# A change to a kernel

A Trainium2 kernel in raw Bass. Each change is traced through the code before it is run; then its result is given, and at the end why.

## The inputs

From the reference program:

~~~python
kernel_name = 'mk_sandwich_d2_jaxref_r8_2efd0b'
~~~

The reference program's inputs, by name, type and shape:

~~~text
L0_attn_x: float32 [8, 256, 128]
L0_attn_Wq: float32 [128, 128]
L0_attn_bq: float32 [128]
L0_attn_Wk: float32 [128, 128]
L0_attn_bk: float32 [128]
L0_attn_Wv: float32 [128, 128]
L0_attn_bv: float32 [128]
L0_attn_Wo: float32 [128, 128]
L0_attn_bo: float32 [128]
L0_attn_J_attn: float32 [16, 8, 8]
L0_attn_lambda_attn: float32 []
L0_ffn_wg: float32 [64, 128]
L0_ffn_shared_w1: float32 [768, 128]
L0_ffn_shared_w2: float32 [128, 384]
L0_ffn_expert_w1: float32 [64, 768, 128]
L0_ffn_expert_w2: float32 [64, 128, 384]
L1_attn_ln_g: float32 [128]
L1_attn_ln_b: float32 [128]
L1_attn_sq_w: float32 [128, 128]
L1_attn_sq_b: float32 [128]
L1_attn_srw_w: float32 [128, 128]
L1_attn_srw_b: float32 [128]
L1_attn_res_scale: float32 [1]
L1_attn_in_proj_w: float32 [128, 512]
L1_attn_conv_w: float32 [256, 4]
L1_attn_conv_b: float32 [256]
L1_attn_x_proj_w: float32 [256, 40]
L1_attn_dt_w: float32 [8, 256]
L1_attn_dt_b: float32 [256]
L1_attn_A_log: float32 [256, 16]
L1_attn_D: float32 [256]
L1_attn_out_proj_w: float32 [256, 128]
L1_ffn_router_w: float32 [128, 8]
L1_ffn_up_w: float32 [7, 128, 512]
L1_ffn_gate_w: float32 [7, 128, 512]
L1_ffn_down_w: float32 [7, 512, 128]
L1_ffn_shared_up_w: float32 [128, 512]
L1_ffn_shared_gate_w: float32 [128, 512]
L1_ffn_shared_down_w: float32 [512, 128]
~~~

## The kernel

This version passes the check below. Parts that the changes do not touch are left out, as marked.

~~~python
from contextlib import ExitStack, contextmanager
import concourse.bass as bass
from concourse import mybir
F32 = mybir.dt.float32
BF16 = mybir.dt.bfloat16
I32 = mybir.dt.int32
ALU = mybir.AluOpType
ACT = mybir.ActivationFunctionType
AX = mybir.AxisListType
P = 128
NB, S, E = 8, 256, 128
TOK = NB * S
NT = TOK // P
TPB = S // P
CH = 512
NCH = TOK // CH
# ... lines 17 to 21 left out
    def sem(name):
        taken.append(nc.alloc_semaphore(prefix + name))
        return taken[-1]
# ... lines 25 to 28 left out
    def __init__(self, eng, sem, passes=None):
        self.eng, self.sem, self.n, self.passes = eng, sem, 0, passes
# ... lines 31 to 38 left out
    def then(self, ins):
        self(ins)
        self.wait()
# ... lines 42 to 72 left out
        at = slice(c * TPC, (c + 1) * TPC)
# ... lines 74 to 96 left out
def attention(nc, io, X, ident, results):
    with ExitStack() as ctx:
        def sb(name, shape, dt=F32):
            return ctx.enter_context(nc.sbuf_tensor(name, shape, dt))
        def psum(name, shape, dt=F32):
            return ctx.enter_context(nc.psum_tensor(name, shape, dt))
        sem = ctx.enter_context(semaphores(nc, "a_"))
# ... lines 104 to 220 left out
            def one(b, s):
                for hh in range(2):
                    u = 2 * b + hh
                    if not isinstance(u, int) or u + 3 < UNITS:
                        stack(b + 1 + hh, 1 - hh, (s + 1 + hh) % 2)
                    if not isinstance(u, int) or u + 1 < UNITS:
                        max_row(u + 1, 1 - hh, (2 * s + hh + 1) % SLOTS)
                    if hh == 0 and (not isinstance(b, int) or b + 2 < NB):
                        bounce_out(b + 2, s)
                for n in range(per_batch):
                    sp.dma_start(cleared_rows[bass.ds(per_batch * b + n, 1)].rearrange("n p x -> (n p) x"), zero[:]
                                 ).then_inc(cleared, 16)
# ... lines 233 to 301 left out
            def one(b, s):
                for hh in range(2):
                    u = 2 * b + hh
                    first = isinstance(u, int) and u == 0
                    for h in range(HU):
                        act.wait_ge(cols_psum, u * HU + h + 1)
                        if not first:
                            act.wait_ge(pv_done, 2 * u - 1 + h // 4)
                        act.activation(PT[:, h], ps2[h % 2][:], ACT.Exp).then_inc(exp_ready, 1)
                        if h == 3 and not first:
                            evacuate(u - 1, 1 - hh)
                        if h == 7 and hh == 0 and not (isinstance(b, int) and b == 0):
                            transposed(b - 1)
# ... lines 315 to 365 left out
            def one(b, s):
                for hh in range(2):
                    u = 2 * b + hh
                    fixed = isinstance(u, int)
                    step.n = first + u * 3
                    for h in range(HU):
                        if not fixed or u + 2 < UNITS:
                            maxima(u + 2, hh, h)
                        if h == 0 and (not fixed or u + 1 < UNITS):
                            split_max(u + 1, 1 - hh)
                        if h == 6 and hh == 1 and (not fixed or b > 0):
                            project(b - 1)
                        if h == 5 and (not fixed or u > 0):
                            normalise(u - 1, 1 - hh)
# ... lines 380 to 475 left out
            def one(b, s, turn):
                for hh in range(2):
                    u, q = 2 * b + hh, 2 * s + hh
                    fixed = isinstance(u, int)
                    pe.wait_ge(max_rows[q], 16 * PARTS * (turn + 1))
                    pe.wait_ge(vb_ready, b + 1)
                    for h in range(HU):
                        by_columns(u, q, h)
                        if not fixed or u + 2 < UNITS:
                            by_rows(u + 2, (q + 2) % SLOTS, turn + s, h)
                        if h == 0 and (not fixed or u + 1 < UNITS):
                            if hh == 0 and (not fixed or b > 1):
                                pe.wait_ge(y_ready, b - 1)
                            if hh == 1 and (not fixed or b > 0):
                                pe.wait_ge(oT_ready, b)
                            max_transposed(u + 1, 1 - hh)
                        if h == 1 and (not fixed or u > 0):
                            pv(u - 1, 1 - hh, s if hh else 1 - s, 1)
                        if h == 4 and hh == 1 and (not fixed or b > 0):
                            if not fixed or u + 1 < UNITS:
                                pe.wait_ge(maxT_ready, u + 2)
                            project(b - 1)
                        if h == 4 and (not fixed or u > 0):
                            to_rows(u - 1, 1 - hh)
                        if h == 5:
                            pv(u, hh, s, 0)
                        if h == 6 and hh == 0 and (not fixed or b > 0):
                            pe.wait_ge(maxT_ready, u + 2)
                            o_transposed(b - 1)
# ... lines 505 to 515 left out
NE, TOPK, CAP, FF = 64, 8, 160, 384
FT = FF // P
GE = 4
NG = NE // GE
# ... lines 520 to 529 left out
def load_group(eng, io, g, W1, W2, loaded):
    eng.dma_start(W1[:], io["w1T"][bass.ds(g, 1)].rearrange("g h e f -> (g h) e f")).then_inc(loaded, 16)
    eng.dma_start(W2[:], io["w2T"][bass.ds(g, 1)].rearrange("g p e j h -> (g p) e j h")).then_inc(loaded, 16)
def route(nc, io, X, ident, rows, slots, tab, ST, W1, W2):
    with ExitStack() as ctx:
        def sb(name, shape, dt=F32):
            return ctx.enter_context(nc.sbuf_tensor("r_" + name, shape, dt))
        def psum(name, shape, dt=F32):
            return ctx.enter_context(nc.psum_tensor("r_" + name, shape, dt))
        sem = ctx.enter_context(semaphores(nc, "r_"))
# ... lines 540 to 547 left out
        one = sb("one", [P, 1])
# ... lines 549 to 552 left out
        early = sb("early", [P, CAP])
# ... lines 554 to 573 left out
        weights_ready, rows_out = sem("weights_ready"), sem("rows_out")
        up_psum, silu_ready, gated, down_psum, down_read = (
            sem("up_psum"), sem("silu_ready"), sem("gated"), sem("down_psum"), sem("down_read"))
# ... lines 577 to 580 left out
        def _(sp):
# ... lines 582 to 588 left out
            sp.dma_start(out[:, :, 0:E], Hn[:]).then_inc(rows_out, 16)
            sp.wait_ge(weights_ready, 1)
            sp.dma_start(out[:, :, E:ROWW], Wt[:]).then_inc(rows_out, 16)
# ... lines 592 to 595 left out
            sp.wait_ge(rows_out, 32)
# ... lines 597 to 599 left out
        def _(pool):
# ... lines 601 to 606 left out
            for n in range(NCH * FT):
# ... lines 608 to 611 left out
                pool.tensor_tensor(act_in[:, c % 2, j, :], silu[:, n % 2], linear[:, n % 2], ALU.mult
                                   ).then_inc(gated, 1)
            pool.wait_ge(picked, 1)
            step.then(pool.tensor_tensor(Wt[:], G[:], M[:], ALU.mult))
            pool.tensor_tensor(Wt[:], Wt[:], per_row(small[:, 2], NE), ALU.mult).then_inc(weights_ready, 1)
        @block.scalar
        def _(act):
            for c in range(NCH):
                act.wait_ge(hT_psum, c + 1)
                act.activation(hT[:, c * CH:(c + 1) * CH], pt[c % 2][:], ACT.Copy).then_inc(hT_ready, 1)
            act.wait_ge(centred, 1)
            act.activation(R[:], G[:], ACT.Exp).then_inc(exp_ready, 1)
            for c in range(NCH):
                for j in range(FT):
                    n = c * FT + j
                    act.wait_ge(up_psum, n + 1)
                    if n > 1:
                        act.wait_ge(gated, n - 1)
                    act.activation(silu[:, n % 2], pairs[n % 2][0][:], ACT.Silu)
                    act.activation(linear[:, n % 2], pairs[n % 2][1][:], ACT.Copy).then_inc(silu_ready, 1)
                act.wait_ge(down_psum, c + 1)
                act.activation(ST[:, c * CH:(c + 1) * CH], pd[:], ACT.Copy).then_inc(down_read, 1)
        @block.vector
        def _(dve):
# ... lines 636 to 660 left out
            v.tensor_tensor(key[:].rearrange("p j h e -> p h j e"), C[:].rearrange("p (h j) e -> p h j e", h=2),
                            M[:].rearrange("p (h j) e -> p h j e", h=2), ALU.mult).then_inc(key_ready, 1)
            dve.wait_ge(keyT_psum, 1)
            step.then(v.tensor_copy(keyT[:], pl[:].rearrange(flat)))
            halves = [keyT[:, i * (TOK // 4):(i + 1) * (TOK // 4)] for i in range(2)]
            behind = late[:, SHIFT:]
            first = step.n
            with dve.Fori(0, ROUNDS) as i:
                done = first + 6 * i
                dve.wait_ge(dve_step, done - 2)
                dve.sem_inc(dve_passes, 1)
                step(v.max(m8[0][:], halves[0]))
                dve.wait_ge(dve_step, done)
                dve.sem_inc(dve_passes, 1)
                step(v.max(m8[1][:], halves[1]))
                dve.wait_ge(dve_step, done + 1)
                step(v.tensor_copy(early[:, bass.ds(8 * i, 8)], m8[0][:]))
                step(v.match_replace(halves[0], m8[0][:], halves[0], 0.0))
                dve.wait_ge(dve_step, done + 2)
# ... lines 680 to 711 left out
        def _(pe):
# ... lines 713 to 724 left out
            for c in range(NCH):
# ... lines 726 to 740 left out
                pe.wait_ge(gated, (c + 1) * FT)
# ... lines 742 to 748 left out
            pe.transpose(pd[:, 0:NSLOT // P], flat_slots[:], ident[0:NSLOT // P, 0:NSLOT // P]).then_inc(slots_psum, 1)
def experts(nc, io, ident, rows, results, tab, W1, W2):
    with ExitStack() as ctx:
        def sb(name, shape, dt=F32):
            return ctx.enter_context(nc.sbuf_tensor("e_" + name, shape, dt))
        def psum(name, shape, dt=F32):
            return ctx.enter_context(nc.psum_tensor("e_" + name, shape, dt))
        sem = ctx.enter_context(semaphores(nc, "e_"))
# ... lines 757 to 775 left out
        up_psum, silu_ready, gated, down_psum, down_ready = (
            sem("up_psum"), sem("silu_ready"), sem("gated"), sem("down_psum"), sem("down_ready"))
# ... lines 778 to 824 left out
            def one(g, s, k):
                ahead = not isinstance(g, int) or g + lead < NG
                if ahead:
                    gather(g + lead, (s + lead) % SLOTS_G, k + (s + lead) // SLOTS_G, 2 * g + lead)
                scatter(g, s, k, 2 * g + lead + 1 if ahead else g + NG)
# ... lines 830 to 833 left out
        def _(act):
            def turned(g, s):
                act.wait_ge(in_psum, g + 1)
                act.activation(GT[s % 2][:], pt[:, 0:GC].rearrange("p c r -> p (c r)"), ACT.Copy).then_inc(in_ready, 1)
            def silus(g, e, first):
                n = GE * g + e
                act.wait_ge(up_psum, n + 1)
                if not (first and e < 2):
                    act.wait_ge(gated, n - 1)
                act.activation(silu[:, e % 2], px2[e % 2][:], ACT.Silu).then_inc(silu_ready, 1)
            def downs(g, j, first):
# ... lines 845 to 847 left out
                act.activation(D_[:, 2 * j * CAP:(2 * j + 2) * CAP], pd[j][:].rearrange("p e c -> p (e c)"),
                               ACT.Copy).then_inc(down_ready, 1)
            turned(0, 0)
            silus(0, 0, True)
            def one(g, s, k):
                first, last = isinstance(g, int) and g == 0, isinstance(g, int) and g == NG - 1
                for e in range(GE):
                    if not (last and e == 3):
                        silus(g if e < 3 else g + 1, (e + 1) % GE, first and e < 3)
                    if e == 2 and not last:
                        turned(g + 1, s + 1)
                    if e == 2:
                        downs(g, 0, first)
                downs(g, 1, first)
            groups(act, one)
        @block.vector
        def _(dve):
            v = dve
            dve.wait_ge(own_ready, 16)
            def gate(g, e, first):
# ... lines 868 to 871 left out
                v.tensor_tensor(A[:, e % 2], px1[e % 2][:], silu[:, e % 2], ALU.mult).then_inc(gated, 1)
# ... lines 873 to 878 left out
            def weigh(g, s, k):
                dve.wait_ge(gathered[s], 16 * GC * (k + 1))
                v.tensor_tensor(wsel[:], G[s][:, :, bass.ds(E + GE * g, GE)], own[:], ALU.mult).then_inc(dve_step, 1)
                dve.wait_ge(dve_step, g + 1)
                v.tensor_reduce(wrow[s % 2][:], wsel[:], AX.X, ALU.add).then_inc(weighed, 1)
            weigh(0, 0, 0)
            gate(0, 0, True)
            def one(g, s, k):
                first, last = isinstance(g, int) and g == 0, isinstance(g, int) and g == NG - 1
                for e in range(GE):
                    if not (last and e == 3):
                        gate(g if e < 3 else g + 1, (e + 1) % GE, first and e < 3)
                    if e == 1 and not first:
                        finish(g - 1, (s - 1) % SLOTS_G, k if s else k - 1)
                    if e == 2 and not last:
                        weigh(g + 1, (s + 1) % SLOTS_G, k + (s + 1) // SLOTS_G)
# ... lines 895 to 897 left out
        def _(pe):
# ... lines 899 to 903 left out
            def up(g, s, k, e, first):
# ... lines 905 to 909 left out
                if not (first and e < 2):
                    pe.wait_ge(gated, n - 1)
# ... lines 912 to 919 left out
            def down(g, slot, e, first):
                n = GE * g + e
                pe.wait_ge(gated, n + 1)
# ... lines 923 to 935 left out
            def one(g, s, k):
                first, last = isinstance(g, int) and g == 0, isinstance(g, int) and g == NG - 1
                after = (s + 1) % SLOTS_G, k + (s + 1) // SLOTS_G
                for e in range(GE):
                    if not (last and e == 3):
                        if e < 3:
                            up(g, s, k, e + 1, first)
                        else:
                            up(g + 1, *after, 0, False)
                    if e == 2 and not last:
                        if not first:
                            pe.wait_ge(out_ready, g)
                        turn(g + 1, *after)
                    if e == 1 and not first:
                        pe.wait_ge(in_ready, g + 1)
                        turn_out(g - 1)
                    down(g, s % 2, e, first)
            groups(pe, one)
            turn_out(NG - 1)
def combine(nc, io, X, ident, results, ST):
    with ExitStack() as ctx:
        def sb(name, shape, dt=F32):
            return ctx.enter_context(nc.sbuf_tensor("c_" + name, shape, dt))
        sem = ctx.enter_context(semaphores(nc, "c_"))
# ... lines 960 to 990 left out
        def _(act):
            for c in range(NCH):
                act.wait_ge(summed, c + 1)
                act.activation(Y[:, c * TPC:(c + 1) * TPC], ps[c][:], ACT.Copy).then_inc(sums_read, 1)
        @block.vector
        def _(dve):
# ... lines 997 to 999 left out
            for c in range(NCH):
                for t in range(c * TPC + 1, (c + 1) * TPC, 2):
                    dve.wait_ge(loaded[t], 16)
                    step(dve.tensor_reduce(odd[:, t // 2, :], Z[:, t].rearrange("p k e -> p e k"), AX.X, ALU.add))
# ... lines 1004 to 1006 left out
                step.then(dve.tensor_tensor(tiles[:, :, 1], tiles[:, :, 1],
                                            odd[:, c * TPC // 2:(c + 1) * TPC // 2], ALU.add))
                norms.statistics(dve, step, 0, c, Y)
                if c:
                    residual(c - 1)
            residual(NCH - 1)
# ... lines 1013 to 1023 stand in the diff
        def psum(name, shape, dt=F32):
            return ctx.enter_context(nc.psum_tensor("m_" + name, shape, dt))
        sem = ctx.enter_context(semaphores(nc, "m_"))
# ... lines 1027 to 1031 left out
        wx = sb("wx", [P, DH, BCR + DR])
# ... lines 1033 to 1035 left out
        alog = sb("alog", [P, DH, DS])
        expA, negA = sb("expa", [P, DH, DS]), sb("nega", [P, DH, DS])
        pick = sb("pick", [BCR, 2 * DS], BF16)
        pickf = sb("pickf", [BCR, 2 * DS])
        diagD = sb("diagd", [P, DH, P])
        gT = sb("gt", [P, NCH, CH])
        hP = sb("hp", [P, NB, PAD + S])
        U, SZ, delta, du = (sb(n, [P, DH, TOK]) for n in ("u", "sz", "delta", "du"))
        dtT = sb("dtT", [DR, TOK])
# ... lines 1045 to 1063 stand in the diff
        padded, taps_ready = sem("padded"), sem("taps_ready")
        conv_ready = sem("conv_ready")
        u_psum, u_ready, z_psum, z_ready = sem("u_psum"), sem("u_ready"), sem("z_psum"), sem("z_ready")
        dbc_psum, dt_ready, bc_read, bc_ready = sem("dbc_psum"), sem("dt_ready"), sem("bc_read"), sem("bc_ready")
        dl_psum, dl_read, e_ready, ln_ready, delta_ready = (
            sem("dl_psum"), sem("dl_read"), sem("e_ready"), sem("ln_ready"), sem("delta_ready"))
# ... lines 1070 to 1076 stand in the diff
        srw_psum, g_ready, tok_psum, tok_read = sem("srw_psum"), sem("g_ready"), sem("tok_psum"), sem("tok_read")
# ... lines 1078 to 1091 stand in the diff
                    u(c)
                if 0 < c <= NCH:
                    dbc(c - 1)
# ... lines 1095 to 1097 left out
        def _(sp):
            for dst, src in ((sq, "sq_w"), (srw, "srw_w"), (win, "in_proj_w"), (wdt, "dt_w"), (pickf, "pick")):
# ... lines 1100 to 1103 left out
            sp.dma_start(wconv[:], io["conv_wT"][:, 0:P].unsqueeze(0).to_broadcast([P, DC, P])).then_inc(loaded, 16)
            sp.dma_start(taps[:], io["conv_w"][P:DI]).then_inc(loaded, 16)
            for n in ("g", "b", "sq_b", "srw_b"):
                sp.dma_start(col(n), io["m_" + n].unsqueeze(1)).then_inc(loaded, 16)
            sp.dma_start(col("scale"), io["res_scale"].unsqueeze(1).to_broadcast([P, 1])).then_inc(loaded, 16)
            for n in ("conv_b", "dt_b", "D"):
# ... lines 1110 to 1123 stand in the diff
            for h in range(DH):
                pool.tensor_scalar(diagD[:, h], ident[:], col("D", h), 1.0, ALU.mult, ALU.mult).then_inc(diag_ready, 1)
            pool.wait_ge(expA_ready, 1)
            pool.tensor_scalar(negA[:], expA[:], -1.0, 1.0, ALU.mult, ALU.mult).then_inc(negA_ready, 1)
            def delta_u(c):
# ... lines 1129 to 1152 stand in the diff
            step = Steps(act, act_step)
            act.wait_ge(loaded, 16 * NLOAD)
            step.then(act.activation(pick[:], pickf[:], ACT.Copy))
            for c in range(NCH):
                act.wait_ge(hT_psum, c + 1)
                act.activation(gT[:, c], bank[c % 2], ACT.Identity, bias=col("b"), scale=col("g")
                               ).then_inc(gT_ready, 1)
            def u(c):
                at = slice(c * CH, (c + 1) * CH)
                act.wait_ge(u_psum, DH * c + 1)
# ... lines 1163 to 1171 stand in the diff
                at = slice(c * CH, (c + 1) * CH)
                for h in range(DH):
                    act.wait_ge(dl_psum, DH * c + h + 1)
                    act.activation(delta[:, h, at], bank[2 + h], ACT.Identity, bias=col("dt_b", h)
                                   ).then_inc(act_step, 1)
                    act.activation(du[:, h, at], bank[2 + h], ACT.Abs, bias=col("dt_b", h)).then_inc(dl_read, 1)
            over_chunks(u, dt, dl)
            act.wait_ge(dl_read, DH * NCH)
            for c in range(NCH):
                at = slice(c * CH, (c + 1) * CH)
                act.activation(du[:, :, at], du[:, :, at], ACT.Exp, scale=-1.0).then_inc(e_ready, 1)
# ... lines 1183 to 1219 stand in the diff
        @block.vector
        def _(dve):
            v = dve
# ... lines 1223 to 1232 left out
            for c in range(NCH):
                dve.wait_ge(sq_psum, c + 1)
                dve.wait_ge(padded, 1)
                v.scalar_tensor_tensor(hP[:, 2 * c:2 * c + 2, PAD:PAD + S],
                                       bank[2 + c % 2].rearrange("p (b t) -> p b t", t=S), col("sq_b"),
                                       gT[:, c].rearrange("p (b t) -> p b t", t=S), ALU.add, ALU.add
                                       ).then_inc(hP_ready, 1)
            def convolve(c):
                dve.wait_ge(u_psum, DH * (c + 1))
# ... lines 1242 to 1248 stand in the diff
                    x = v.scalar_tensor_tensor(u[:, :, back:], raw[:, :, 0:S - back], taps[:, k:k + 1],
                                               u[:, :, back:], ALU.mult, ALU.add)
                    if k < DC - 2:
                        step.then(x)
                x.then_inc(conv_ready, 1)
            def b_and_c(c):
# ... lines 1255 to 1260 stand in the diff
                step(v.tensor_copy(BC[32:64, at], rest[32:64, :]))
                step.then(v.tensor_copy(tmp[64:96, :], rest[64:96, :]))
# ... lines 1263 to 1269 stand in the diff
                step.then(v.tensor_scalar(lost[c], du[:, :, at], 1.0, -1.0, ALU.add, ALU.add))
                step.then(v.tensor_tensor(lost[c], du[:, :, at], lost[c], ALU.subtract))
# ... lines 1272 to 1307 stand in the diff
                                       ALU.add, ALU.mult).then_inc(g_ready, 1)
            gate(0)
            for c in range(NCH):
                if c + 1 < NCH:
                    gate(c + 1)
                at = slice(c * TPC, (c + 1) * TPC)
                dve.wait_ge(tok_psum, c + 1)
                v.scalar_tensor_tensor(N2[:, at], bank[c].rearrange("p (t e) -> p t e", e=E), col("scale"), N1[:, at],
                                       ALU.mult, ALU.add).then_inc(tok_read, 1)
# ... lines 1317 to 1322 left out
        def _(pe):
# ... lines 1324 to 1332 left out
            for c in range(NCH):
# ... lines 1334 to 1338 left out
                pe.matmul(bank[2 + c % 2], sq[:], gT[:, c], start=True, stop=True).then_inc(sq_psum, 1)
            pe.wait_ge(taps_ready, 1)
            def u(c):
                pe.wait_ge(hP_ready, c + 1)
                first, second = (bank[4 + 2 * (c % 2) + j].rearrange("p (b t) -> p b t", t=S) for j in range(DH))
                if c > 1:
                    pe.wait_ge(u_ready, DH * (c - 2) + 1)
# ... lines 1346 to 1353 left out
            def dbc(c):
                pe.wait_ge(u_ready, DH * (c + 1))
# ... lines 1356 to 1371 left out
            pe.wait_ge(u_ready, DH * NCH)
            for i in range(DH * NCH):
                c, h = i // DH, i % DH
                if i > 3:
                    pe.wait_ge(z_ready, i - 3)
                pe.matmul(bank[4 + i % 4].rearrange("p (b t) -> p b t", t=S), win[:, DI + h * P:DI + (h + 1) * P],
                          hP[:, 2 * c:2 * c + 2, PAD:PAD + S], start=True, stop=True).then_inc(z_psum, 1)
            pe.wait_ge(bc_ready, NCH)
# ... lines 1380 to 1425 stand in the diff
                                  start=(h == 0), stop=(h == DH - 1))
                m.then_inc(out_psum, 1)
            def turn_back(c):
                pe.wait_ge(g_ready, c + 1)
                for j in range(TPC):
                    t = c * TPC + j
                    m = pe.transpose(bank[c][:, j * P:(j + 1) * P], U[:, 0, t * P:(t + 1) * P], ident[:])
                m.then_inc(tok_psum, 1)
            project(0)
            for c in range(NCH):
# ... lines 1436 to 1438 left out
                pe.matmul(bank[4 + c], srw[:], gT[:, c], start=True, stop=True).then_inc(srw_psum, 1)
# ... lines 1440 to 1446 left out
TILES = NT + NR
NROW = TILES * P
ALPHA = 2.0
def switch(nc, io, X, ident, xs, ys, out):
    with ExitStack() as ctx:
        def sb(name, shape, dt=F32):
            return ctx.enter_context(nc.sbuf_tensor("s_" + name, shape, dt))
        def psum(name, shape, dt=F32):
            return ctx.enter_context(nc.psum_tensor("s_" + name, shape, dt))
        sem = ctx.enter_context(semaphores(nc, "s_"))
# ... lines 1457 to 1490 left out
        px, py = px_[:, 0:P], py_[:, 0:E]
# ... lines 1492 to 1514 left out
        def _(sp):
# ... lines 1516 to 1526 left out
            def load(j, s):
                sp.dma_start(xt[s][:], src[bass.ds(j, 1)].rearrange("t p c -> (t p) c")).then_inc(x_in[s], 16)
            def store(j, s):
                sp.wait_ge(y_ready, j + 1)
                sp.dma_start(dst[bass.ds(j, 1)].rearrange("t p c -> (t p) c"), yt[s][:]).then_inc(y_out[s], 16)
# ... lines 1532 to 1538 left out
            done = (TILES - 4) // 4 * 4
# ... lines 1540 to 1586 left out
        def _(act):
            for c in range(NCH):
                act.wait_ge(hT_psum, c + 1)
                act.activation(hT[:, c * CH:(c + 1) * CH], pu[c % 2][:], ACT.Copy).then_inc(hT_ready, 1)
            act.wait_ge(centred, 1)
            act.activation(pr[1][:], pr[0][:], ACT.Exp).then_inc(exp_ready, 1)
            def shared_silu(c, half):
                for j in range(half * RT // 2, (half + 1) * RT // 2):
# ... lines 1595 to 1598 left out
                    act.activation(sgate[:, n % 2], pg[n % 2][:], ACT.Silu).then_inc(sh_silu, 1)
            def shared_read(c):
                act.wait_ge(sd_psum, c + 1)
                act.activation(ST[:, c * CH:(c + 1) * CH], pr_[:], ACT.Copy).then_inc(sd_read, 1)
# ... lines 1603 to 1610 left out
            def turned(j, s):
# ... lines 1612 to 1614 left out
                act.activation(xT[s][:], px, ACT.Copy).then_inc(xT_ready, 1)
            def silu(j, s):
# ... lines 1617 to 1619 left out
                act.activation(gl[s][:], pg[s][:], ACT.Silu).then_inc(silu_ready, 1)
            def hidden_turned(j, s):
# ... lines 1622 to 1624 left out
                act.activation(hidT[s][:], ph[:], ACT.Copy).then_inc(hT2_ready, 1)
# ... lines 1626 to 1628 left out
            def one(j, s):
                if not (isinstance(j, int) and j >= TILES - 2):
                    turned(j + 2, s)
                if not (isinstance(j, int) and j >= TILES - 1):
                    silu(j + 1, 1 - s)
                hidden_turned(j, s)
# ... lines 1635 to 1637 left out
        def _(dve):
# ... lines 1639 to 1684 left out
            def shared(c):
                for j in range(RT):
# ... lines 1687 to 1690 left out
                    v.tensor_tensor(sact[:, c % 2, j], sgate[:, n % 2], pu[n % 2][:], ALU.mult).then_inc(sh_gated, 1)
# ... lines 1692 to 1738 left out
        def _(pe):
# ... lines 1740 to 1789 left out
            def turn(j, s4, k4):
# ... lines 1791 to 1793 left out
                pe.transpose(px, xt[s4][:, 0:E], ident[:]).then_inc(xT_psum, 1)
# ... lines 1795 to 1822 left out
            def one(j, s4, k4):
                last = isinstance(j, int)
                if not (last and j >= TILES - 2):
                    turn(j + 2, (s4 + 2) % 4, k4 + (s4 + 2) // 4)
                if not (last and j >= TILES - 1):
                    up(j + 1, (s4 + 1) % 2)
                if not (last and j == 0):
                    down(j - 1, (s4 + 1) % 2)
                hidden(j, s4 % 2)
# ... lines 1832 to 1853 left out
def sandwich(nc, io, out):
    rows = nc.dram_tensor("expert_rows", (TOK, ROWW), F32, kind="Internal").ap()
    results = nc.dram_tensor("pick_results", (NZ, E), F32, kind="Internal").ap()
# ... lines 1857 to 1862 stand in the diff
        attention(nc, io, X, ident, results)
        with ExitStack() as ffn:
            ST = ffn.enter_context(nc.sbuf_tensor("shared_T", [P, TOK], F32))
            tab = ffn.enter_context(nc.sbuf_tensor("row_table", [P, NG, 2, GC], I32))
            W1 = [ffn.enter_context(nc.sbuf_tensor(f"w1_{i}", [P, GE, 2 * FF], F32)) for i in range(2)]
            W2 = [ffn.enter_context(nc.sbuf_tensor(f"w2_{i}", [P, GE, FT, E], F32)) for i in range(2)]
# ... lines 1869 to 1875 stand in the diff
    import concourse.bacc as bacc
    from concourse.bass_utils import run_bass_kernel_spmd
# ... lines 1878 to 1895 left out
    pick = np.zeros((3 * bc_rows, bc_rows), np.float32)
# ... lines 1897 to 1917 left out
    io, fed = {}, {}
    for name, array in arrays.items():
        fed[f"in_{name}_dram"] = np.ascontiguousarray(array)
        io[name] = nc.dram_tensor(f"in_{name}_dram", array.shape, mybir.dt.from_np(array.dtype),
                                  kind="ExternalInput").ap()
# ... lines 1923 to 1926 left out
~~~

## The check

Each version is built for the chip and then run in the instruction-level simulator with its race detector on. The run must end, and the outputs must be finite and agree with the reference within bounds. A version can fail by a data race, a semaphore race, a deadlock, NaN or inf, wrong values, a read of memory that it has not written, or a refusal by the build. The simulator fills memory that was never written with NaN and refuses most reads of bytes that still belong to an earlier tile.

## Change 1, to the kernel above

~~~diff
--- before.py
+++ after.py
@@ -1013,11 +1013,12 @@
 DI, DS, DR, DC = 256, 16, 8, 4
 DH = DI // P
 PAD = DC - 1
-TH = TOK // 2
-HB = TH // S
-HCH = TH // CH
+UN = NCH * DS
+BG = 4
+BRING = 4
+HRING = 3
 BCR = 3 * 2 * DS
-def mamba(nc, io, X, ident):
+def mamba(nc, io, X, ident, brows):
     with ExitStack() as ctx:
         def sb(name, shape, dt=F32):
             return ctx.enter_context(nc.sbuf_tensor("m_" + name, shape, dt))
@@ -1045,19 +1046,21 @@
         BC = sb("bc", [BCR, TOK], BF16)
         rest = sb("rest", [BCR, CH])
         tmp = sb("tmp", [BCR, CH], BF16)
-        Bn, Cn = ([sb(f"{n}{i}", [P, TH]) for i in range(2)] for n in ("bn", "cn"))
-        dA = [[sb(f"da{i}{h}", [P, HB, S]) for h in range(DH)] for i in range(2)]
-        dBu = [[sb(f"dbu{i}{h}", [P, TH]) for h in range(DH)] for i in range(2)]
-        hst = [sb(f"h{h}", [P, TH]) for h in range(DH)]
-        hC = [[sb(f"hc{i}{h}", [P, TH]) for h in range(DH)] for i in range(2)]
-        acc = [psum(f"acc{i}", [P, CH]) for i in range(4)]
-        pB, pC = psum("pb", [P, TH]), psum("pc", [P, TH])
-        bank = [x[:] for x in acc] + [x[:, c * CH:(c + 1) * CH] for x in (pB, pC) for c in range(HCH)]
+        Brow = sb("brow", [DS, TOK])
+        Bs = [sb(f"bs{i}", [P, BG, CH]) for i in range(BRING)]
+        dBu = [sb(f"dbu{i}", [P, DH, CH]) for i in range(2)]
+        hst = [sb(f"h{i}", [P, DH, CH]) for i in range(2)]
+        hC = [sb(f"hc{i}", [P, DH, CH]) for i in range(HRING)]
+        spare = [sb(f"spare{i}", [P, DH, CH]) for i in range(2)]
+        logs = (hC[0][:], hC[1][:], gT[:, 0:DH], gT[:, DH:2 * DH])
+        acc = [psum(f"acc{h}", [P, CH]) for h in range(DH)]
+        pC = [psum(f"pc{i}", [P, CH]) for i in range(2)]
+        dA = [psum(f"da{i}", [P, DH, 2, S]) for i in range(2)]
+        bank = ([x[:] for x in (*acc, *pC)]
+                + [x[:, h].rearrange("p b t -> p (b t)") for x in dA for h in range(DH)])
         vecs = {"g": 0, "b": 1, "sq_b": 2, "srw_b": 3, "scale": 4, "conv_b": 6, "dt_b": 8, "D": 10}
         def col(name, i=0):
             return vec[:, vecs[name] + i:vecs[name] + i + 1]
-        def halves(x):
-            return x.rearrange("p (h t) -> p h t", h=DH)
         loaded = sem("loaded")
         norms, n1_ready, n2_ready, x_done = Norms(sb, sem, 3), sem("n1_ready"), sem("n2_ready"), sem("x_done")
         hT_psum, gT_ready, sq_psum, hP_ready = sem("hT_psum"), sem("gT_ready"), sem("sq_psum"), sem("hP_ready")
@@ -1070,7 +1073,9 @@
         du_ready, diag_ready, expA_ready, dA_zero = (
             sem("du_ready"), sem("diag_ready"), sem("expA_ready"), sem("dA_zero"))
         negA_ready = sem("negA_ready")
-        b_psum, c_psum, b_ready, c_ready = sem("b_psum"), sem("c_psum"), sem("b_ready"), sem("c_ready")
+        c_psum, rows_ready = sem("c_psum"), sem("rows_ready")
+        rows_out = [sem(f"rows_out{c}") for c in range(NCH)]
+        b_loaded = [sem(f"b_loaded{i}") for i in range(BRING)]
         dA_ready, dBu_ready, h_ready, hC_ready, hC_used = (
             sem("dA_ready"), sem("dBu_ready"), sem("h_ready"), sem("hC_ready"), sem("hC_used"))
         y_gated, out_psum, out_ready = sem("y_gated"), sem("out_psum"), sem("out_ready")
@@ -1078,14 +1083,9 @@
         dve_step, pool_step, act_step = sem("dve_step"), sem("pool_step"), sem("act_step")
         block = ctx.enter_context(nc.Block())
         NLOAD = 21
-        def over_states(eng, one):
-            one(0, 0)
-            one(1, 1)
-            with eng.Fori(1, DS // 2 - 1) as i:
-                for s in range(2):
-                    one(2 * i + s, s)
-            one(DS - 2, 0)
-            one(DS - 1, 1)
+        def units():
+            for m in range(UN):
+                yield m, m // DS, m % DS, m % 2
         def over_chunks(u, dbc, dl):
             for c in range(NCH + 2):
                 if c < NCH:
@@ -1110,14 +1110,28 @@
                 for h in range(DH):
                     sp.dma_start(col(n, h), io["m_" + n][h * P:(h + 1) * P].unsqueeze(1)).then_inc(loaded, 16)
             sp.wait_ge(loaded, 16 * NLOAD)
+            def rows_to_dram(c):
+                sp.wait_ge(rows_ready, c + 1)
+                sp.dma_start(brows[:, c * CH:(c + 1) * CH], Brow[:, c * CH:(c + 1) * CH]).then_inc(rows_out[c], 16)
+            def spread(p):
+                c, g = p // (DS // BG), p % (DS // BG)
+                sp.wait_ge(rows_out[c], 16)
+                if p >= BRING:
+                    sp.wait_ge(dBu_ready, BG * (p - BRING + 1))
+                sp.dma_start(Bs[p % BRING][:], brows[g * BG:(g + 1) * BG, c * CH:(c + 1) * CH].unsqueeze(0)
+                             .to_broadcast([P, BG, CH])).then_inc(b_loaded[p % BRING], 16)
+            rows_to_dram(0)
+            for p in range(BRING):
+                spread(p)
+            for c in range(1, NCH):
+                rows_to_dram(c)
+            for p in range(BRING, UN // BG):
+                spread(p)
         @block.gpsimd
         def _(pool):
             step = Steps(pool, pool_step)
             norms.prepare(pool)
             pool.memset(hP[:, :, 0:PAD], 0.0).then_inc(padded, 1)
-            for i in range(2):
-                for h in range(DH):
-                    pool.memset(dA[i][h][:, :, 0:1], 0.0).then_inc(dA_zero, 1)
             norms.roots(pool, step, 0)
             norms.roots(pool, step, 1)
             pool.wait_ge(loaded, 16 * NLOAD)
@@ -1129,24 +1143,18 @@
                 pool.wait_ge(delta_ready, c + 1)
                 at = slice(c * CH, (c + 1) * CH)
                 pool.tensor_tensor(du[:, :, at], delta[:, :, at], U[:, :, at], ALU.mult).then_inc(du_ready, 1)
-            for c in range(HCH):
-                delta_u(c)
-            pool.wait_ge(du_ready, HCH)
-            for hf in range(2):
-                def one(n, s):
-                    m = hf * DS + n
-                    for h in range(DH):
-                        k = m * DH + h
-                        pool.wait_ge(b_ready, m + 1)
-                        if not (isinstance(m, int) and m < 2):
-                            pool.wait_ge(h_ready, k - 2 * DH + 1)
-                        pool.tensor_tensor(dBu[s][h][:], du[:, h, hf * TH:(hf + 1) * TH], Bn[s][:], ALU.mult
-                                           ).then_inc(dBu_ready, 1)
-                    if hf == 0 and isinstance(n, int) and n == 0:
-                        for c in range(HCH, NCH):
-                            delta_u(c)
-                        pool.wait_ge(du_ready, NCH)
-                over_states(pool, one)
+            delta_u(0)
+            for m, c, n, s in units():
+                if n == 0:
+                    if c + 1 < NCH:
+                        delta_u(c + 1)
+                    pool.wait_ge(du_ready, c + 1)
+                if m % BG == 0:
+                    pool.wait_ge(b_loaded[m // BG % BRING], 16 * (m // BG // BRING + 1))
+                if m > 1:
+                    pool.wait_ge(h_ready, m - 1)
+                row = Bs[m // BG % BRING][:, m % BG, :].unsqueeze(1).to_broadcast([P, DH, CH])
+                pool.tensor_tensor(dBu[s][:], du[:, :, c * CH:(c + 1) * CH], row, ALU.mult).then_inc(dBu_ready, 1)
             norms.roots(pool, step, 2)
         @block.scalar
         def _(act):
@@ -1163,9 +1171,10 @@
                 act.activation(U[:, 0, at], bank[4 + 2 * (c % 2)], ACT.Silu, bias=col("conv_b", 0)
                                ).then_inc(u_ready, 1)
                 act.wait_ge(conv_ready, c + 1)
-                act.activation(U[:, 1, at], dBu[0][c % 2][:, 0:CH], ACT.Silu).then_inc(u_ready, 1)
+                act.activation(U[:, 1, at], dBu[0][:, c % 2, :], ACT.Silu).then_inc(u_ready, 1)
             def dt(c):
                 act.wait_ge(dbc_psum, c + 1)
+                act.activation(Brow[:, c * CH:(c + 1) * CH], bank[c % 2][0:DS, :], ACT.Copy).then_inc(rows_ready, 1)
                 act.activation(dtT[:, c * CH:(c + 1) * CH], bank[c % 2][BCR:BCR + DR, :], ACT.Copy
                                ).then_inc(dt_ready, 1)
             def dl(c):
@@ -1183,37 +1192,24 @@
             act.activation(expA[:], alog[:], ACT.Exp).then_inc(expA_ready, 1)
             for c in range(NCH):
                 act.wait_ge(e_ready, c + 1)
-                act.activation(halves(hC[c // 2][c % 2][:]), du[:, :, c * CH:(c + 1) * CH], ACT.Ln, bias=1.0
+                act.activation(logs[c], du[:, :, c * CH:(c + 1) * CH], ACT.Ln, bias=1.0
                                ).then_inc(ln_ready, 1)
             for i in range(DH * NCH):
                 c, h = i // DH, i % DH
                 act.wait_ge(z_psum, i + 1)
                 act.activation(SZ[:, h, c * CH:(c + 1) * CH], bank[4 + i % 4], ACT.Silu).then_inc(z_ready, 1)
-            act.wait_ge(dA_zero, 2 * DH)
+            act.wait_ge(dA_zero, 2)
             act.wait_ge(negA_ready, 1)
-            for hf in range(2):
-                act.wait_ge(delta_ready, HCH * (hf + 1))
-                def one(n, s):
-                    m = hf * DS + n
-                    early = isinstance(m, int) and m < 2
-                    act.wait_ge(b_psum, m + 1)
-                    if not early:
-                        act.wait_ge(dBu_ready, DH * (m - 1))
-                    act.activation(Bn[s][:], pB[:], ACT.Copy).then_inc(b_ready, 1)
-                    for h in range(DH):
-                        k = m * DH + h
-                        if not early:
-                            act.wait_ge(h_ready, k - 2 * DH + 1)
-                        act.activation(dA[s][h][:, :, 1:S],
-                                       delta[:, h, hf * TH:(hf + 1) * TH].rearrange("p (b t) -> p b t", t=S)[:, :, 1:S],
-                                       ACT.Exp, scale=negA[:, h, bass.ds(n, 1)]).then_inc(dA_ready, 1)
-                    act.wait_ge(c_psum, m + 1)
-                    if isinstance(m, int) and m == 0:
-                        act.wait_ge(delta_ready, NCH)
-                    if not early:
-                        act.wait_ge(hC_ready, DH * (m - 1))
-                    act.activation(Cn[s][:], pC[:], ACT.Copy).then_inc(c_ready, 1)
-                over_states(act, one)
+            for m, c, n, s in units():
+                if n == 0:
+                    act.wait_ge(delta_ready, c + 1)
+                if m > 1:
+                    act.wait_ge(h_ready, m - 1)
+                for h in range(DH):
+                    x = act.activation(dA[s][:, h, :, 1:S],
+                                       delta[:, h, c * CH:(c + 1) * CH].rearrange("p (b t) -> p b t", t=S)[:, :, 1:S],
+                                       ACT.Exp, scale=negA[:, h, n:n + 1])
+                x.then_inc(dA_ready, 1)
             for c in range(NCH):
                 act.wait_ge(out_psum, c + 1)
                 act.activation(gT[:, c], bank[c], ACT.Copy).then_inc(out_ready, 1)
@@ -1242,7 +1238,7 @@
                 if c > 1:
                     dve.wait_ge(u_ready, DH * (c - 1))
                 raw = bank[4 + 2 * (c % 2) + 1].rearrange("p (b t) -> p b t", t=S)
-                u = dBu[0][c % 2][:, 0:CH].rearrange("p (b t) -> p b t", t=S)
+                u = dBu[0][:, c % 2, :].rearrange("p (b t) -> p b t", t=S)
                 step.then(v.tensor_scalar(u, raw, taps[:, DC - 1:DC], col("conv_b", 1), ALU.mult, ALU.add))
                 for k in range(DC - 1):
                     back = DC - 1 - k
@@ -1255,6 +1251,7 @@
                 at = slice(c * CH, (c + 1) * CH)
                 dve.wait_ge(dbc_psum, c + 1)
                 dve.wait_ge(dt_ready, c + 1)
+                dve.wait_ge(rows_ready, c + 1)
                 step.then(v.tensor_copy(BC[:, at], bank[c % 2][0:BCR, :]))
                 v.tensor_tensor(rest[:], bank[c % 2][0:BCR, :], BC[:, at], ALU.subtract).then_inc(bc_read, 1)
                 dve.wait_ge(bc_read, c + 1)
@@ -1263,7 +1260,7 @@
                 v.tensor_tensor(BC[64:96, at], rest[64:96, :], tmp[64:96, :], ALU.subtract).then_inc(bc_ready, 1)
                 dve.wait_ge(bc_ready, c + 1)
             over_chunks(convolve, b_and_c, lambda c: None)
-            lost = [halves(x[:]) for x in (*hst, *Cn)]
+            lost = [x[:] for x in (*hst, *spare[:2])]
             for c in range(NCH):
                 at = slice(c * CH, (c + 1) * CH)
                 dve.wait_ge(e_ready, c + 1)
@@ -1272,36 +1269,43 @@
             for c in range(NCH):
                 at = slice(c * CH, (c + 1) * CH)
                 dve.wait_ge(ln_ready, c + 1)
-                step.then(v.tensor_tensor(lost[c], lost[c], halves(hC[c // 2][c % 2][:]), ALU.add))
+                step.then(v.tensor_tensor(lost[c], lost[c], logs[c], ALU.add))
                 v.scalar_tensor_tensor(delta[:, :, at], delta[:, :, at], 0.0, lost[c], ALU.max, ALU.add
                                        ).then_inc(delta_ready, 1)
+            dve.wait_ge(z_ready, DH * NCH)
+            for i in range(2):
+                v.memset(dA[i][:, :, :, 0:1], 0.0).then_inc(dA_zero, 1)
             dve.wait_ge(delta_ready, NCH)
-            for hf in range(2):
-                def one(n, s):
-                    m = hf * DS + n
-                    early = isinstance(m, int) and m < 2
-                    for h in range(DH):
-                        k = m * DH + h
-                        dve.wait_ge(dA_ready, k + 1)
-                        dve.wait_ge(dBu_ready, k + 1)
-                        if not (isinstance(m, int) and m < 1):
-                            dve.wait_ge(hC_ready, k - DH + 1)
-                        v.tensor_tensor_scan(hst[h][:], dA[s][h][:].rearrange("p b t -> p (b t)"), dBu[s][h][:], 0.0,
-                                             ALU.mult, ALU.add).then_inc(h_ready, 1)
-                    for h in range(DH):
-                        k = m * DH + h
-                        dve.wait_ge(h_ready, k + 1)
-                        dve.wait_ge(c_ready, m + 1)
-                        if not early:
-                            dve.wait_ge(hC_used, k - 2 * DH + 1)
-                        v.tensor_tensor(hC[s][h][:], hst[h][:], Cn[s][:], ALU.mult).then_inc(hC_ready, 1)
-                over_states(dve, one)
-                dve.wait_ge(hC_used, DS * DH * (hf + 1))
-                dve.wait_ge(z_ready, DH * NCH)
+            dve.wait_ge(dA_zero, 2)
+            def advance(m, s):
+                dve.wait_ge(dA_ready, m + 1)
+                dve.wait_ge(dBu_ready, m + 1)
+                if m > 1:
+                    dve.wait_ge(hC_ready, m - 1)
+                v.tensor_tensor_scan(hst[s][:].rearrange("p h t -> p (h t)"),
+                                     dA[s][:].rearrange("p h b t -> p (h b t)"),
+                                     dBu[s][:].rearrange("p h t -> p (h t)"), 0.0, ALU.mult, ALU.add
+                                     ).then_inc(h_ready, 1)
+            def read_out(m, s):
+                dve.wait_ge(h_ready, m + 1)
+                dve.wait_ge(c_psum, m + 1)
+                if m >= HRING:
+                    dve.wait_ge(hC_used, m - HRING + 1)
+                v.tensor_tensor(hC[m % HRING][:], hst[s][:], pC[s][:].unsqueeze(1).to_broadcast([P, DH, CH]), ALU.mult
+                                ).then_inc(hC_ready, 1)
+            def gated(c):
+                dve.wait_ge(hC_used, DS * (c + 1))
                 for h in range(DH):
-                    for c in range(HCH):
-                        at = slice(hf * TH + c * CH, hf * TH + (c + 1) * CH)
-                        v.tensor_tensor(SZ[:, h, at], SZ[:, h, at], acc[2 * h + c][:], ALU.mult).then_inc(y_gated, 1)
+                    at = slice(c * CH, (c + 1) * CH)
+                    v.tensor_tensor(SZ[:, h, at], SZ[:, h, at], acc[h][:], ALU.mult).then_inc(y_gated, 1)
+            advance(0, 0)
+            for m, c, n, s in units():
+                if m + 1 < UN:
+                    advance(m + 1, (m + 1) % 2)
+                read_out(m, s)
+                if c and n == 0:
+                    gated(c - 1)
+            gated(NCH - 1)
             def gate(c):
                 dve.wait_ge(srw_psum, c + 1)
                 v.scalar_tensor_tensor(U[:, 0, c * CH:(c + 1) * CH], bank[4 + c], col("srw_b"), gT[:, c],
@@ -1380,46 +1384,29 @@
             pe.wait_ge(dl_read, DH * NCH)
             pe.wait_ge(diag_ready, DH)
             pe.wait_ge(z_ready, DH * NCH)
-            for hf in range(2):
-                def spread(n, hf=hf):
-                    m = hf * DS + n
-                    for p, row, read, done in ((pB, 0, b_ready, b_psum), (pC, DS, c_ready, c_psum)):
-                        if not (isinstance(m, int) and m == 0):
-                            pe.wait_ge(read, m)
-                        for c in range(HCH):
-                            x = pe.matmul(p[:, c * CH:(c + 1) * CH],
-                                          pick[:, bass.ds(n + row, 1)].to_broadcast([BCR, P]),
-                                          BC[:, hf * TH + c * CH:hf * TH + (c + 1) * CH], start=True, stop=True)
-                        x.then_inc(done, 1)
-                def add(n, s, last=False):
+            def broadcast(m, c, n, s):
+                if m > 1:
+                    pe.wait_ge(hC_ready, m - 1)
+                pe.matmul(pC[s][:], pick[:, DS + n:DS + n + 1].to_broadcast([BCR, P]), BC[:, c * CH:(c + 1) * CH],
+                          start=True, stop=True).then_inc(c_psum, 1)
+            def add(m, c, n):
+                if n == 0:
+                    if c:
+                        pe.wait_ge(y_gated, DH * c)
                     for h in range(DH):
-                        pe.wait_ge(hC_ready, (hf * DS + n) * DH + h + 1)
-                        for c in range(HCH):
-                            x = pe.matmul(acc[2 * h + c][:], ident[:], hC[s][h][:, c * CH:(c + 1) * CH],
-                                          start=False, stop=last)
-                        x.then_inc(hC_used, 1)
-                def one(n, s):
-                    first, last = isinstance(n, int) and n == 0, isinstance(n, int) and n == DS - 1
-                    if first and hf == 0:
-                        spread(0)
-                    if not last:
-                        spread(n + 1)
-                    elif hf == 0:
-                        spread(0, hf=1)
-                    if first:
-                        if hf:
-                            pe.wait_ge(y_gated, DH * HCH)
-                        for h in range(DH):
-                            for c in range(HCH):
-                                pe.matmul(acc[2 * h + c][:], diagD[:, h],
-                                          U[:, h, hf * TH + c * CH:hf * TH + (c + 1) * CH], start=True, stop=False)
-                    else:
-                        add(n - 1, 1 - s)
-                over_states(pe, one)
-                add(DS - 1, 1, last=True)
-            pe.wait_ge(y_gated, 2 * DH * HCH)
-            pe.wait_ge(b_ready, 2 * DS)
-            pe.wait_ge(c_ready, 2 * DS)
+                        pe.matmul(acc[h][:], diagD[:, h], U[:, h, c * CH:(c + 1) * CH], start=True, stop=False)
+                pe.wait_ge(hC_ready, m + 1)
+                for h in range(DH):
+                    x = pe.matmul(acc[h][:], ident[:], hC[m % HRING][:, h, :], start=False, stop=(n == DS - 1))
+                x.then_inc(hC_used, 1)
+            broadcast(0, 0, 0, 0)
+            for m, c, n, s in units():
+                if m + 1 < UN:
+                    broadcast(m + 1, (m + 1) // DS, (m + 1) % DS, (m + 1) % 2)
+                add(m, c, n)
+            pe.wait_ge(y_gated, DH * NCH)
+            pe.wait_ge(h_ready, UN)
+            pe.wait_ge(hC_ready, UN)
             def project(c):
                 for h in range(DH):
                     m = pe.matmul(bank[c], wout[:, h, :], SZ[:, h, c * CH:(c + 1) * CH],
@@ -1857,6 +1844,7 @@
     slots = nc.dram_tensor("expert_slots", (NSLOT,), F32, kind="Internal").ap()
     xs = nc.dram_tensor("sorted_rows", (NROW, XW), F32, kind="Internal").ap()
     ys = nc.dram_tensor("sorted_results", (NROW + 1, E), F32, kind="Internal").ap()
+    brows = nc.dram_tensor("state_inputs", (DS, TOK), F32, kind="Internal").ap()
     with ExitStack() as ctx:
         X = ctx.enter_context(nc.sbuf_tensor("X", [P, NT, E], F32))
         ident = ctx.enter_context(nc.sbuf_tensor("identity", [P, P], F32))
@@ -1869,7 +1857,7 @@
             route(nc, io, X, ident, rows, slots, tab, ST, W1, W2)
             experts(nc, io, ident, rows, results, tab, W1, W2)
             combine(nc, io, X, ident, results, ST)
-        mamba(nc, io, X, ident)
+        mamba(nc, io, X, ident, brows)
         switch(nc, io, X, ident, xs, ys, out)
 def kernel(**inputs):
     import numpy as np
~~~

### Trace

1. The diff, hunk by hunk.
   - Constants: half-sequence sizes go; UN = 4*16 = 64, BG = 4, BRING = 4, HRING = 3. `mamba` gains `brows`.
   - Buffers: Bn/Cn, SBUF dA, four dBu, two hst and four hC are replaced by Brow, Bs[4], dBu[2], hst[2], hC[3], spare[2]. `logs` aliases hC and gT. PSUM becomes acc[2], pC[2], dA[2].
   - Semaphores: b_psum, b_ready and c_ready go; rows_ready, rows_out[4] and b_loaded[4] come.
   - `units()` replaces the rolled loop.
   - SP: `rows_to_dram` and `spread`.
   - Pool: dA memset removed; dBu per unit from Bs.
   - ACT: Brow copy, new conv scratch view, `logs`, dA exponentials into PSUM.
   - DVE: rows_ready wait, `lost`, dA memset, `advance`/`read_out`/`gated`.
   - PE: `broadcast`/`add` and new closing waits.
   - `sandwich`: a DRAM tensor `state_inputs`.

2. PSUM layout. acc is two tensors of 512 fp32, pC two more, and each dA is 2*2*256*4 = 4096 bytes, two banks. That is 2+2+4 = 8 banks, exactly the space. `bank` is [acc0, acc1, pC0, pC1, dA0h0, dA0h1, dA1h0, dA1h1], eight views of [128, 512], so old indices 0 to 7 still name distinct whole banks.

3. SBUF. The removed buffers took 16+16+16+8+16 = 72 KiB per partition. The new ones take 8 (Brow) + 32 (Bs) + 8 + 8 + 12 + 8 = 76 KiB. Growth is 4096 bytes. Printed shapes: X 8192, ident 512, U/SZ/delta/du 65536, dtT 8192, gT 8192, hP 8288, BC 4096, rest 2048, tmp 1024, diagD 1024, wx 832, A tables 384, pick 192, new set 77824; sum 186336 against about 208 KiB. The declarations of N1, N2, the weights and the Norms scratch are left out, so the total cannot be formed. This stays a residual risk.

4. Brow. ACT copies `bank[c % 2][0:DS, :]` after `dbc_psum >= c+1`. Could DVE read that bank at once? DVE waits `dt_ready` and the added `rows_ready >= c+1` before its copy. `bc_read` therefore also follows the ACT read. PE's own reuse wait in dbc is left out; any wait on bc_read covers the new read.

5. DRAM round trip. SP waits `rows_ready >= c+1`, writes chunk c and raises rows_out[c] by 16. `spread(p)` waits rows_out[c] >= 16 before reading. The Trainium skill's page "DMA: Bandwidth & Descriptors" says queue order does not order a dependent DMA and the full semaphore count does; that wait is present, with one semaphore per chunk. p = 0..3 all give c = 0; p = 4 gives c = 1, whose rows_to_dram(1) is issued earlier. p = 15 gives c = 3, g = 3, rows 12 to 15.

6. Bs ring. p = 4 overwrites Bs[0] after `dBu_ready >= 4*(4-4+1)` = 4, so units 0..3 finished reading. p = 15 waits 48, units 44..47, group 11: right. Pool at m = 0 waits b_loaded[0] >= 16; at m = 16, b_loaded[0] >= 32; at m = 60, b_loaded[3] >= 64. Can two DMAs in flight feed one semaphore? The p+4 transfer needs group p's products, which followed the wait for p, so no.

7. Pool's product. At n == 0 of chunk c it issues delta_u(c+1) and waits `du_ready >= c+1`; delta_u(0) precedes the loop and delta_u(1) comes at m = 0. delta_ready for a chunk follows DVE's last use of du and, through ln_ready, ACT's read of it. Operands are [128,2,512] in SBUF, legal for GpSimd. dBu[s] is rewritten at m = 2 after h_ready >= 1, the scan of unit 0. The older contents of dBu[0] are conv scratch read by ACT; those reads precede e_ready on ACT's strict FIFO, and delta_ready follows e_ready.

8. Aliases for softplus. logs[2] = gT[:, 0:2] and logs[3] = gT[:, 2:4], each [128,2,512]. Might gT still be read? The sq matmuls and hP additions read it; u matmuls wait `hP_ready`, and ACT has consumed u_psum for all four chunks before Ln. These reads are over. logs[0..1] are hC[0..1], read before `delta_ready >= 4`, which DVE waits for before the scans. `lost` names hst[0..1] and spare[0..1], four distinct buffers, written before they are read.

9. dA zeros. The Pool memset had to go, since GpSimd cannot touch PSUM. DVE waits z_ready >= 8, so ACT's last reads of banks 4 to 7 are complete, then memsets column 0 of every sequence in both tensors. dA_zero reaches 2, and both ACT and DVE wait for it. ACT writes only 1:S, so the zeros survive. The fp32 output satisfies the PSUM write rule.

10. ACT exponentials. At m = 2 ACT waits h_ready >= 1, at m = 63 h_ready >= 62: units through m-2 are scanned. It then writes dA[s] while DVE may scan dA[1-s], separate banks. dA_ready is raised on the h = 1 instruction only; ScalarE is strict FIFO, so the h = 0 write comes earlier. Chunk c waits delta_ready >= c+1.

11. Scan. The flattened length is 2*2*256 = 1024 for all three operands, with one PSUM input, as VectorE allows. State leaks at h or b edges? Column 0 multiplies by zero at each of the four starts. The hst slot: advance(m) waits hC_ready >= m-1, meaning read_out(m-2) completed; that is the last reader of the slot.

12. read_out. It waits h_ready and c_psum at m+1. At m = 3 it waits hC_used >= 1, unit 0 of ring slot 0; at m = 63, 61, unit 60. Inputs are hst in SBUF and pC in PSUM, broadcast over h: legal. PE rewrites pC[s] for m after hC_ready >= m-1, the read of m-2; the other slot is another bank. Its first use follows dl_read >= 8, which freed banks 2 and 3.

13. Accumulation. acc[0] and acc[1] are separate banks, so the start flags do not clear each other's bits. At m = 16 PE waits y_gated >= 2 before start=True. DVE at m = 16 does advance(17), read_out(16), then gated(0) waiting hC_used >= 16. PE's add(15) needs only hC_ready >= 16, available. Is there a cycle? read_out(16) needs c_psum 17 from broadcast(16), issued before add(15), and hC_used >= 14. advance(17) needs dA_ready and dBu_ready 18, whose waits are h_ready >= 16. None needs y_gated. At m = 63, gated(3) waits 64 and PE then waits y_gated >= 8: it closes.

14. SP and Pool together. Pool at m = 16 needs Bs[0] for group 4, which needs dBu_ready >= 4 and rows_out[1]; rows_ready comes from the early dbc phase. No circular wait.

15. Afterwards. project writes banks 0 to 3 after y_gated 8 and hC_ready 64; banks 4 to 7 are reused after h_ready 64, so the scans are complete. gT is rewritten after out_psum. The removed b_ready/c_ready waits guarded pB and Cn, which no longer exist.

16. Values. B now arrives as fp32 from the same rows; C still uses pick column DS+n, as before. Each unit adds both halves through ident, and D*u opens the sum.

17. Weighing. No race, cycle, unwritten read or wrong index was found. The riskiest new access is the Bs load through DRAM, closed by `sp.wait_ge(rows_out[c], 16)` and `dBu_ready`. What remains is the 4 KiB of SBUF growth with unseen declarations. The forecast is that the version should pass.

Verdict before the run: it passes the check (chance of passing: 84 in 100).

### Result

The version passed the check. It also gave the right result on a Trainium2 chip.

## Why change 1 passed

A near version failed with a semaphore race:

~~~text
SemaphoreRace: SP (I-6007) waits for semaphore $134 m_rows_out >= 32, which can be met by SP (I-6001) (incremented it to 32) and also by SP (I-6005) (incremented it to 64): on hardware the wait may pass after either.
~~~

From that version to this one:

~~~diff
--- before.py
+++ after.py
@@ -1074,5 +1074,7 @@
             sem("du_ready"), sem("diag_ready"), sem("expA_ready"), sem("dA_zero"))
         negA_ready = sem("negA_ready")
-        c_psum, rows_ready, rows_out, b_loaded = sem("c_psum"), sem("rows_ready"), sem("rows_out"), sem("b_loaded")
+        c_psum, rows_ready = sem("c_psum"), sem("rows_ready")
+        rows_out = [sem(f"rows_out{c}") for c in range(NCH)]
+        b_loaded = [sem(f"b_loaded{i}") for i in range(BRING)]
         dA_ready, dBu_ready, h_ready, hC_ready, hC_used = (
             sem("dA_ready"), sem("dBu_ready"), sem("h_ready"), sem("hC_ready"), sem("hC_used"))
@@ -1111,12 +1113,12 @@
             def rows_to_dram(c):
                 sp.wait_ge(rows_ready, c + 1)
-                sp.dma_start(brows[:, c * CH:(c + 1) * CH], Brow[:, c * CH:(c + 1) * CH]).then_inc(rows_out, 16)
+                sp.dma_start(brows[:, c * CH:(c + 1) * CH], Brow[:, c * CH:(c + 1) * CH]).then_inc(rows_out[c], 16)
             def spread(p):
                 c, g = p // (DS // BG), p % (DS // BG)
-                sp.wait_ge(rows_out, 16 * (c + 1))
+                sp.wait_ge(rows_out[c], 16)
                 if p >= BRING:
                     sp.wait_ge(dBu_ready, BG * (p - BRING + 1))
                 sp.dma_start(Bs[p % BRING][:], brows[g * BG:(g + 1) * BG, c * CH:(c + 1) * CH].unsqueeze(0)
-                             .to_broadcast([P, BG, CH])).then_inc(b_loaded, 16)
+                             .to_broadcast([P, BG, CH])).then_inc(b_loaded[p % BRING], 16)
             rows_to_dram(0)
             for p in range(BRING):
@@ -1149,5 +1151,5 @@
                     pool.wait_ge(du_ready, c + 1)
                 if m % BG == 0:
-                    pool.wait_ge(b_loaded, 16 * (m // BG + 1))
+                    pool.wait_ge(b_loaded[m // BG % BRING], 16 * (m // BG // BRING + 1))
                 if m > 1:
                     pool.wait_ge(h_ready, m - 1)
~~~

The most fragile place is the trip of B through DRAM. SP issues `rows_to_dram(1)`, `(2)` and `(3)` back to back, so three writes to `brows` can be in flight when `spread(4)` must know that chunk 1 has landed.

The line that keeps it right is `sp.wait_ge(rows_out[c], 16)`. Each chunk has its own semaphore, and only that chunk's DMA adds 16 to it.

The near version used one `rows_out` and waited for `16 * (c + 1)`. For chunk 1 that is 32, the value in the message. The checker found that SP I-6001, which brings the count to 32, could meet the wait, and so could I-6005, which brings it to 64. SP issues the four writes in chunk order and each adds 16, so these are the chunk 1 and chunk 3 writes.

The deciding rule is behind the message: an increment that a wait does not count must be ordered after the wait or after the increments that the wait counts, and the writes of chunks 2 and 3 were ordered after neither. The DMA page gives the hardware reason: a DMA's increment of 16 is built from up to 16 engines that finish independently, so a later DMA's early completions can fill the count before the earlier one has fully landed. `spread(4)` could then read stale rows of `brows`.

The same edit splits `b_loaded` by ring slot. The message does not name that semaphore, so whether sharing it alone would fail is not run.

The trace in hindsight. The forecast was right. Step 5 decided it, with "one semaphore per chunk" and the wait on the full 16. Step 6 did the same for the ring by asking "Can two DMAs in flight feed one semaphore?" and closing it through `dBu_ready`. Its values 4, 48, 32 and 64 recount correctly.

One reason in step 15 is wrong. PE's removed closing wait on `c_ready` guarded the PSUM tensor `pC`, which ACT copied into `Cn`; `pC` still exists, and `pe.wait_ge(hC_ready, UN)` now guards its last read by DVE. The conclusion of the step holds, since it names that wait. The SBUF figures also recount: 72 KiB removed, 76 KiB added, 186336 bytes printed.

Step 3 left a doubt over unseen declarations; the accepted build settles that the kernel fits. Step 4 leaned on PE's unseen wait in `dbc`, and the first claim of step 16, "from the same rows", on the unseen layout of `wx`. The simulator pass, with its race detector on and the values compared, supports both, and so does the chip's right result.

To carry over. When a change issues several DMAs before waiting for an earlier one, check that each increment of a wait's semaphore that the wait does not count is ordered after that wait, or after the increments that the wait counts.
